# A change to a kernel

A Trainium2 kernel in raw Bass. Each change is traced through the code before it is run; then its result is given, and at the end why.

## The inputs

From the reference program:

~~~python
kernel_name = 'mk_xattn_ffn_d1_seqx_r8_43a415'
~~~

The reference program's inputs, by name, type and shape:

~~~text
x: float32 [128, 64, 128]
ctx_1024: float32 [128, 64, 128]
L0_xattn_Wq: float32 [128, 128]
L0_xattn_bq: float32 [128]
L0_xattn_Wk: float32 [128, 128]
L0_xattn_bk: float32 [128]
L0_xattn_Wv: float32 [128, 128]
L0_xattn_bv: float32 [128]
L0_xattn_Wo: float32 [128, 128]
L0_xattn_bo: float32 [128]
L0_ffn_Wr: float32 [8, 128]
L0_ffn_br: float32 [8]
L0_ffn_W1: float32 [8, 512, 128]
L0_ffn_b1: float32 [8, 512]
L0_ffn_W2: float32 [8, 128, 512]
L0_ffn_b2: float32 [8, 128]
~~~

## The kernel

This version passes the check below.

~~~python
import concourse.bass as bass
from concourse import mybir
from contextlib import ExitStack
import numpy as np
P = 128
D = 128
SEQ = 64
BATCH = 128
TOK = BATCH * SEQ
NT = TOK // P
GT = 4
NG = NT // GT
GW = GT * P
H = 16
DK = D // H
HP = H // 2
E = 8
F = 512
FC = F // P
CAP = TOK + P
NB = TOK // P + E - 1
PADS = NB - TOK // P
ROWS = E * CAP + PADS * P
KR = 4
ST = 8
NS = NT // ST
RR = 8
ID, MU, RS = D, D + 1, D + 2
RW = D + 4
WEW = F + FC + D
EPS = 1e-5
SCALE = float(1.0 / np.sqrt(np.float32(DK)))
C_ID, C_TRI, C_ONE, C_OB, C_JM, C_PREF, C_BASE, C_LIM, C_BLK, C_EPS, C_1H, C_END = np.cumsum(
    [0, P, P, P, 2 * 32, 4 * SEQ, E, E, NT, NB, 1, 8]).tolist()
(W_Q, W_K, W_V, W_BQ, W_BK, W_O, W_BV, W_BO, W_R, W_BR, W_END) = np.cumsum(
    [0, D, D, D, 1, 1, D, P, D, E, E]).tolist()
def constants():
    c = np.zeros((P, C_END), np.float32)
    p = np.arange(P)
    c[:, C_ID:C_ID + P] = np.eye(P)
    c[:, C_TRI:C_TRI + P] = p[:, None] < p[None, :]
    c[:, C_ONE:C_ONE + P] = 1
    for s in range(2):
        for r in range(2):
            a = C_OB + 32 * s + 16 * s + DK * r
            c[SEQ * r:SEQ * r + SEQ, a:a + DK] = 1
    for j in range(4):
        c[(p // DK) % 4 == j, C_JM + SEQ * j:C_JM + SEQ * (j + 1)] = 1
    c[:, C_PREF:C_PREF + E] = E - np.arange(E)
    c[:, C_BASE:C_BASE + E] = CAP * np.arange(E)
    c[:, C_LIM:C_LIM + NT] = P * np.arange(NT)
    c[:, C_BLK:C_BLK + NB] = np.arange(NB)
    c[:, C_EPS] = EPS
    c[:, C_1H:C_1H + 8] = 1.5
    pad = np.zeros((P, RW), np.float32)
    pad[:, ID] = np.full(P, TOK, np.int32).view(np.float32)
    ids = np.ascontiguousarray(np.arange(TOK, dtype=np.int32).reshape(NT, P).T)
    return c, pad, ids
M_BN = 4
M_MOM = 11
M_INV = (15, 16)
M_SEED = 12
M_CEN = 13
M_TR = 15
M_LG = 16
M_TOP = 21
M_HOT = 22
M_RANK = 22
M_POS = 23
INV_STEPS = 12
M_XR = 24
M_OUT = M_XR + 3
RK = 2 * P + ST * E
STEPS = NT - ST + M_OUT + ST
class Step:
    def __init__(self, it, r, ring):
        self.it, self.r, self.ring = it, r, ring
        self.n = it * ring + r
    def back(self, k):
        q, r = divmod(self.r - k, self.ring)
        return Step(self.it + q if q else self.it, r, self.ring)
    def turn(self, k):
        return self.it * (self.ring // k) + self.r // k + 1
    def batch(self, m):
        if self.r != m % ST:
            return None
        j = self.it - m // ST if m >= ST else self.it
        return None if isinstance(j, int) and not 0 <= j < NS else j
def need(eng, sem, value):
    if not isinstance(value, int) or value > 0:
        eng.wait_ge(sem, value)
def steps(eng, first, last, ring, body, peel=0, tail=0):
    lo = -(-max(first, peel) // ring)
    hi = (last - tail) // ring
    for n in range(first, lo * ring):
        body(Step(n // ring, n % ring, ring))
    if hi - lo > 1:
        with eng.Fori(lo, hi) as it:
            for r in range(ring):
                body(Step(it, r, ring))
    else:
        hi = lo
    for n in range(hi * ring, last):
        body(Step(n // ring, n % ring, ring))
def build(nc, x, ctxT, wts, we, w2, con, pad, ids, out):
    f32, i32 = mybir.dt.float32, mybir.dt.int32
    ALU, ACT, AX = mybir.AluOpType, mybir.ActivationFunctionType, mybir.AxisListType
    x_v = x.rearrange("(t p) d -> p t d", p=P)
    rows = nc.dram_tensor("rows", (ROWS, RW), f32).ap()
    ctx = ExitStack()
    with ctx:
        def sb(name, *shape, dt=f32):
            return ctx.enter_context(nc.sbuf_tensor(name, list(shape), dt))
        def sem(name):
            return ctx.enter_context(nc.semaphore(name))
        def sems(name, n):
            return [sem(f"{name}{i}") for i in range(n)]
        X = sb("X", P, NT, RW)
        BIG = sb("BIG", P, 3 * TOK)
        QT = BIG[:, 0:TOK]
        KT = BIG[:, TOK:2 * TOK]
        V = BIG[:, 2 * TOK:3 * TOK]
        C = sb("C", P, C_END)
        ident, tri, ones = C[:, C_ID:C_ID + P], C[:, C_TRI:C_TRI + P], C[:, C_ONE:C_ONE + P]
        W = sb("W", P, W_END)
        WQ, WK, WV, WO, BV = (W[:, a:a + D] for a in (W_Q, W_K, W_V, W_O, W_BV))
        BO = W[:, W_BO:W_BO + D]
        BQK = W[:, W_BQ:W_BQ + 2]
        WR, BR = W[:, W_R:W_R + E], W[:, W_BR:W_BR + E]
        XC = sb("XC", P, ST, D)
        X1T = sb("X1T", P, 2, 2, P)
        STAT2, MS2 = sb("STAT2", P, ST, 6), sb("MS2", P, 4, ST)
        MINUS, HALF, VAR2, Y, YY = sb("MINUS", P, ST), sb("HALF", P, ST), sb("VAR2", P, ST), sb("Y", P, ST), sb("YY", P, ST)
        LG, PREF = sb("LG", P, ST, E), sb("PREF", P, ST, E)
        TOP = sb("TOP", P, ST)
        HOT = sb("HOT", P, ST + 1, E)
        XR = sb("XR", P, 4, RW)
        BASE = sb("BASE", P, E)
        POS = sb("POS", P, ST + 1, E)
        DEST = sb("DEST", P, ST)
        STAT = sb("STAT", P, GT, 6)
        MS = sb("MS", P, 4, GT)
        MV = sb("MV", P, 2, 2, GT)
        SD = sb("SD", P, 2, GT)
        RSTD = sb("RSTD", P, GT)
        QS = sb("QS", P, KR, P)
        KJ = sb("KJ", P, 2, 2, 4, SEQ)
        KM = sb("KM", P, KR, 2, H, SEQ)
        SB = sb("SB", P, 2, H * SEQ)
        MX = sb("MX", P, 2, H)
        PT = sb("PT", P, 2, HP, P)
        XN = SB[:].rearrange("p r (t d) -> p (r t) d", d=D)[:, 0:2 * GT, :].rearrange("p (r t) d -> p r t d", r=2)
        XNT = SB[:, 1, :].rearrange("p (r w) -> p r w", r=2)
        CT = PT[:].rearrange("p r (k a) d -> p (r k) (a d)", k=2)
        VP = sb("VP", P, 2, 2, HP, 32)
        RD = sb("RD", P, P)
        OT = sb("OT", P, 2, P)
        def big(at, *shape):
            n = int(np.prod(shape))
            v = BIG[:, at:at + n]
            if len(shape) == 2:
                v = v.rearrange("p (a b) -> p a b", a=shape[0])
            if len(shape) == 3:
                v = v.rearrange("p (a b c) -> p a b c", a=shape[0], b=shape[1])
            return v, at + n
        at = 0
        PADR, at = big(at, RW)
        CMP, at = big(at, NB * E)
        TE, at = big(at, 6, E)
        TB, at = big(at, 4, NB)
        WE, at = big(at, E, WEW)
        RT, at = big(at, RR, RW)
        RN, at = big(at, 4, P)
        XT, at = big(at, 2, P)
        km = KM[:].rearrange("p r b h k -> p (r b h k)")
        W2 = km[:, 0:E * F].rearrange("p (e c d) -> p e c d", e=E, c=FC)
        WS = km[:, E * F:E * F + 4 * WEW].rearrange("p (r f) -> p r f", r=4)
        HT = SB[:, 0, :].rearrange("p (r f) -> p r f", r=2)
        YO = SB[:, 1, :].rearrange("p (r d) -> p r d", r=RR)
        assert at <= 3 * TOK
        IDS = sb("IDS", P, NT, dt=i32)
        DESTI = sb("DESTI", P, ST, dt=i32)
        TABI = sb("TABI", 1, 2, NB, dt=i32)
        CNTI = sb("CNTI", 1, E, dt=i32)
        PS = ctx.enter_context(nc.psum_tensor("PS", [P, 8 * 512], f32))
        def bank(k, n=1):
            return PS[:, 512 * k:512 * (k + n)]
        con_in, w_in, ids_in, w2_in = sem("con_in"), sem("w_in"), sem("ids_in"), sem("w2_in")
        x_in, ct_in = sems("x_in", 4), sems("ct_in", 4)
        stat_done, mv_done, sd_done, rstd_done, xn_done = (sem(n) for n in ("stat_done", "mv_done", "sd_done", "rstd_done", "xn_done"))
        xt_done, xnt_ready = sem("xt_done"), sem("xnt_ready")
        q_done, k_done, v_done = sem("q_done"), sem("k_done"), sem("v_done")
        q_kept, k_kept, v_kept = sem("q_kept"), sem("k_kept"), sem("v_kept")
        bo_mm, bo_ready, xb_done = sem("bo_mm"), sem("bo_ready"), sem("xb_done")
        zeroed = sem("zeroed")
        qs_in, km_in = sems("qs_in", KR), sems("km_in", KR)
        kj_done, vp_done = sem("kj_done"), sem("vp_done")
        s_done, mx_done, sub_done, exp_done = (sem(n) for n in ("s_done", "mx_done", "sub_done", "exp_done"))
        pt_done, pt_ready, od_done, rd_done, ot_ready = (sem(n) for n in ("pt_done", "pt_ready", "od_done", "rd_done", "ot_ready"))
        wo_done, x1_done = sem("wo_done"), sem("x1_done")
        half_done, gap_done, half2, gap2 = (sem(n) for n in ("half_done", "gap_done", "half2", "gap2"))
        stat2, mv2, inv_step, xc_done, scaled = (sem(n) for n in ("stat2", "mv2", "inv_step", "xc_done", "scaled"))
        seed_step = sem("seed_step")
        id_done, xt2_done, x1t_ready = (sem(n) for n in ("id_done", "xt2_done", "x1t_ready"))
        lgp_done, lg_ready, top_done, eq_done, pref_done, best_done, hot_done = (
            sem(n) for n in ("lgp_done", "lg_ready", "top_done", "eq_done", "pref_done", "best_done", "hot_done"))
        rank_done, zero_row, pos_done, posm_done, dest_done, desti_done = (
            sem(n) for n in ("rank_done", "zero_row", "pos_done", "posm_done", "dest_done", "desti_done"))
        base_carry = sem("base_carry")
        routed, sent, xr_ready = sems("routed", 4), sem("sent"), sem("xr_ready")
        padr_in, pads_out, pad_out = sem("padr_in"), sem("pads_out"), sem("pad_out")
        cnt_ready, tab_step, tab_ready = sem("cnt_ready"), sem("tab_step"), sem("tab_ready")
        rt_in, ws_ready, y_out = sems("rt_in", RR), sem("ws_ready"), sems("y_out", RR)
        we_in, rn_done = sem("we_in"), sem("rn_done")
        bx_done, bxt_ready, h_done, hb_done, h_ready = (sem(n) for n in ("bx_done", "bxt_ready", "h_done", "hb_done", "h_ready"))
        y_done, yx_done, yo_ready = sem("y_done"), sem("yx_done"), sem("yo_ready")
        block = ctx.enter_context(nc.Block())
        @block.sync
        def _(sp):
            def load_group(s):
                def go(before):
                    if before:
                        sp.wait_ge(stat_done, s.n - 3)
                    sp.dma_start(X[:, bass.ds(s.n * GT, GT), 0:D], x_v[:, bass.ds(s.n * GT, GT), :]).then_inc(x_in[s.r], 16)
                    if isinstance(s.n, int) and s.n == 0:
                        sp.dma_start(C[:], con).then_inc(con_in, 16)
                        sp.dma_start(W[:], wts).then_inc(w_in, 16)
                        sp.dma_start(IDS[:], ids).then_inc(ids_in, 16)
                    if before:
                        sp.wait_ge(v_done, s.n - 3)
                        sp.wait_ge(k_done, s.n - 3)
                    sp.dma_start(CT[:, s.r, :], ctxT[:, bass.ds(s.n * GW, GW)]).then_inc(ct_in[s.r], 16)
                go(not isinstance(s.n, int) or s.n >= 4)
            steps(sp, 0, NG, 4, load_group, peel=4)
            sp.wait_ge(zeroed, 2)
            sp.wait_ge(q_kept, 1)
            def spread(s):
                need(sp, s_done, s.n - KR + 1)
                sp.dma_start(QS[:, s.r, :], QT[:, bass.ds(s.n * P, P)]).then_inc(qs_in[s.r], 16)
                sp.wait_ge(kj_done, s.n + 1)
                for g in range(4):
                    r = slice(32 * g, 32 * g + 32)
                    sp.dma_start(KM[r, s.r, :, 4 * g:4 * g + 4, :], KJ[r, s.r % 2]).then_inc(km_in[s.r], 16)
            for n in range(KR):
                spread(Step(0, n, KR))
            sp.wait_ge(q_kept, NG)
            steps(sp, KR, NT, KR, spread, peel=4)
            sp.wait_ge(s_done, NT)
            sp.dma_start(W2, w2).then_inc(w2_in, 16)
            sp.wait_ge(vp_done, NT)
            for r in range(KR):
                sp.wait_ge(qs_in[r], 16 * (NT // KR))
            sp.dma_start(PADR[:], pad).then_inc(padr_in, 16)
            sp.dma_start(WE[:], we).then_inc(we_in, 16)
            sp.wait_ge(padr_in, 16)
            for k in range(PADS):
                sp.dma_start(rows[E * CAP + k * P:E * CAP + (k + 1) * P, :], PADR[:]).then_inc(pads_out, 16)
            sp.wait_ge(cnt_ready, 1)
            for e in range(E // 2):
                end = sp.value_load(CNTI[0:1, e:e + 1], min_val=0, max_val=ROWS - P)
                sp.dma_start(rows[bass.ds(end, P), :], PADR[:]).then_inc(pads_out, 16)
            sp.wait_ge(tab_ready, 1)
            sp.wait_ge(pads_out, 16 * (PADS + E))
            for q in range(4):
                sp.wait_ge(routed[q], 16 * NT // 4)
            def load_block(s):
                whole = not isinstance(s.n, int)
                if whole or s.n < NB:
                    row = sp.value_load(TABI[0:1, 0, bass.ds(s.n, 1)], min_val=0, max_val=ROWS - P)
                    need(sp, y_out[s.r], 16 * s.it)
                    sp.dma_start(RT[:, s.r, :], rows[bass.ds(row, P), :]).then_inc(rt_in[s.r], 16)
            steps(sp, 0, NB, RR, load_block, peel=RR)
        @block.gpsimd
        def _(pool):
            nc.gpsimd.memset(KM[:], 0.0).then_inc(zeroed, 1)
            nc.gpsimd.memset(VP[:], 0.0).then_inc(zeroed, 1)
            pool.wait_ge(ids_in, 16)
            nc.gpsimd.tensor_copy(X[:, :, ID:ID + 1].bitcast(i32), IDS[:].unsqueeze(2)).then_inc(id_done, 1)
            nc.gpsimd.memset(X[:, :, RS + 1:RW], 0.0).then_inc(id_done, 1)
            pool.wait_ge(bo_ready, 1)
            def add_bias(s):
                pool.wait_ge(xn_done, s.n + 1)
                g = X[:, bass.ds(s.n * GT, GT), 0:D]
                nc.gpsimd.tensor_tensor(g, g, BO.unsqueeze(1).to_broadcast([P, GT, D]), ALU.add).then_inc(xb_done, 1)
            jmask = C[:, C_JM:C_JM + 4 * SEQ].rearrange("p (j k) -> p j k", j=4)
            def copies(s):
                whole = not isinstance(s.n, int)
                b2 = s.back(2)
                if whole or b2.n >= 0:
                    pool.wait_ge(km_in[b2.r % KR], 64 * b2.turn(KR))
                for b in range(2):
                    k = KT[:, bass.ds(s.n * P + SEQ * b, SEQ)].unsqueeze(1).to_broadcast([P, 4, SEQ])
                    last = nc.gpsimd.tensor_tensor(KJ[:, s.r % 2, b], k, jmask, ALU.mult)
                last.then_inc(kj_done, 1)
            steps(pool, 0, NG - 4, 2, add_bias)
            pool.wait_ge(k_kept, 1)
            for n in range(KR):
                copies(Step(0, n, ST))
                add_bias(Step(0, NG - 4 + n, NG))
            pool.wait_ge(k_kept, NG)
            pool.wait_ge(v_kept, NG)
            pool.wait_ge(zeroed, 2)
            pool.wait_ge(id_done, 2)
            last_row, last_token = pool.to_reg(ROWS - 1), pool.to_reg(TOK - 1)
            def newton(j, first, last):
                ops = []
                for turn in range(INV_STEPS // 4):
                    end = Y[:] if turn < INV_STEPS // 4 - 1 else X[:, bass.ds(j * ST, ST), RS]
                    ops += [lambda: nc.gpsimd.tensor_tensor(YY[:], Y[:], Y[:], ALU.mult),
                            lambda: nc.gpsimd.tensor_tensor(YY[:], YY[:], HALF[:], ALU.mult),
                            lambda: nc.gpsimd.tensor_tensor(YY[:], C[:, C_1H:C_1H + ST], YY[:], ALU.subtract),
                            lambda dst=end: nc.gpsimd.tensor_tensor(dst, YY[:], Y[:], ALU.mult)]
                for k in range(first, last):
                    ops[k]().then_inc(inv_step, 1)
                    pool.wait_ge(inv_step, INV_STEPS * j + k + 1)
            def masks(s):
                whole = not isinstance(s.n, int)
                if whole or KR <= s.n < NT:
                    copies(s)
                if whole or 3 <= s.n < NT + 3:
                    t = s.back(3)
                    need(pool, od_done, t.n - 1)
                    for z in range(2):
                        dst = VP[:, t.r % 2].rearrange("p b (c z) m -> p (b c) z m", z=2)[:, :, z, 16 * z:16 * z + 16].rearrange("p g (r w) -> p g r w", w=DK)
                        v = V[:, bass.ds(t.n * P, P)].rearrange("p (g z w) -> p g z w", z=2, w=DK)[:, :, z, :].unsqueeze(2).to_broadcast([P, 8, 2, DK])
                        own = C[:, C_OB:C_OB + 16].rearrange("p (r w) -> p r w", w=DK).unsqueeze(1).to_broadcast([P, 8, 2, DK])
                        last = nc.gpsimd.tensor_tensor(dst, v, own, ALU.mult)
                    last.then_inc(vp_done, 1)
                j = s.batch(M_OUT)
                if j is not None:
                    pool.wait_ge(dest_done, j + 1)
                    for q in range(4):
                        need(pool, routed[q], 16 * (ST // 4) * j)
                    pool.sem_inc(sent, 1)
                    nc.gpsimd.tensor_copy(DESTI[:], DEST[:]).then_inc(desti_done, 1)
                    pool.wait_ge(desti_done, j + 1)
                    pool.sem_inc(sent, 1)
                j = s.batch(M_INV[0])
                if j is not None:
                    pool.wait_ge(seed_step, 4 * j + 4)
                    newton(j, 0, 6)
                j = s.batch(M_INV[1])
                if j is not None:
                    newton(j, 6, INV_STEPS)
                for t in range(ST):
                    j = s.batch(M_OUT + t)
                    if j is not None:
                        pool.wait_ge(xr_ready, j * ST + t + 1)
                        pool.sem_inc(sent, 1)
                        nc.gpsimd.indirect_dma_start(
                            out=rows, out_offset=bass.IndirectOffsetOnAxis(ap=DESTI[:, t:t + 1], axis=0),
                            in_=XR[:, t % 4, :], in_offset=None,
                            bounds_check=last_row, oob_is_err=False).then_inc(routed[t % 4], 16)
            steps(pool, 0, STEPS, ST, masks, peel=32, tail=STEPS - NT)
            def home(s):
                pool.wait_ge(yo_ready, s.n + 1)
                pool.sem_inc(sent, 1)
                nc.gpsimd.indirect_dma_start(
                    out=out, out_offset=bass.IndirectOffsetOnAxis(ap=RT[:, s.r, ID:ID + 1].bitcast(i32), axis=0),
                    in_=YO[:, s.r, :], in_offset=None, bounds_check=last_token, oob_is_err=False).then_inc(y_out[s.r], 16)
            steps(pool, 0, NB, RR, home)
            for r in range(RR):
                pool.wait_ge(y_out[r], 16 * len(range(r, NB, RR)))
        @block.scalar
        def _(act):
            act.wait_ge(con_in, 16)
            act.wait_ge(w_in, 16)
            def root(n, dst, src, slots, mv, sd, rstd):
                need(act, rstd, n + 1 - slots)
                act.wait_ge(mv, n + 1)
                nc.scalar.activation(dst, src, ACT.Sqrt, bias=C[:, C_EPS:C_EPS + 1]).then_inc(sd, 1)
            def keep(t):
                whole = not isinstance(t.n, int)
                if whole or t.n < NG:
                    root(t.n, SD[:, t.r, :], MV[:, t.r, 1, :], 2, mv_done, sd_done, rstd_done)
                if not whole and t.n < 1:
                    return
                s = t.back(1)
                act.wait_ge(xt_done, s.n + 1)
                need(act, q_done, s.n - 1)
                nc.scalar.copy(XNT[:, s.r, :], bank(s.r)).then_inc(xnt_ready, 1)
                act.wait_ge(k_done, s.n + 1)
                nc.scalar.activation(KT[:, bass.ds(s.n * GW, GW)], bank(4 + s.r), ACT.Identity, bias=BQK[:, 1:2]).then_inc(k_kept, 1)
                act.wait_ge(q_done, s.n + 1)
                nc.scalar.activation(QT[:, bass.ds(s.n * GW, GW)], bank(2 + s.r), ACT.Identity, bias=BQK[:, 0:1]).then_inc(q_kept, 1)
            steps(act, 0, NG + 1, 2, keep, peel=4, tail=1)
            def softmax(s):
                whole = not isinstance(s.n, int)
                for i in range(4):
                    j = s.batch(M_CEN + i)
                    if j is not None:
                        act.wait_ge(mv2, j + 1)
                        need(act, xt2_done, 4 * j - 3 + i)
                        for t in (2 * i, 2 * i + 1):
                            last = nc.scalar.activation(XC[:, t, :], X[:, bass.ds(j * ST + t, 1), 0:D].rearrange("p a d -> p (a d)"),
                                                        ACT.Identity, bias=MINUS[:, t:t + 1])
                        last.then_inc(xc_done, 1)
                for i in range(4):
                    j = s.batch(M_TR + 1 + i)
                    if j is not None:
                        act.wait_ge(xt2_done, 4 * j + i + 1)
                        need(act, lgp_done, 4 * j + i - 1)
                        nc.scalar.copy(X1T[:, i % 2].rearrange("p t d -> p (t d)"), bank(7)[:, 0:2 * P]).then_inc(x1t_ready, 1)
                for t in range(ST):
                    j = s.batch(M_XR + t)
                    if j is not None:
                        turn = 2 * j + t // 4
                        need(act, routed[t % 4], 16 * turn)
                        act.wait_ge(inv_step, INV_STEPS * (j + 1))
                        nc.scalar.copy(XR[:, t % 4, :], X[:, bass.ds(j * ST + t, 1), :].rearrange("p a w -> p (a w)")).then_inc(xr_ready, 1)
                if whole or s.n < NT:
                    act.wait_ge(sub_done, s.n + 1)
                    nc.scalar.activation(SB[:, s.r % 2, :], SB[:, s.r % 2, :], ACT.Exp, scale=SCALE).then_inc(exp_done, 1)
                if whole or 1 <= s.n < NT + 1:
                    b = s.back(1)
                    act.wait_ge(pt_done, b.n + 1)
                    need(act, od_done, b.n - 1)
                    nc.scalar.copy(PT[:, b.r % 2].rearrange("p a b -> p (a b)"), bank(4, 2)).then_inc(pt_ready, 1)
            steps(act, 0, STEPS, ST, softmax, peel=32, tail=STEPS - NT)
            act.wait_ge(padr_in, 16)
            act.wait_ge(cnt_ready, 1)
            for e in range(E // 2, E):
                end = act.value_load(CNTI[0:1, e:e + 1], min_val=0, max_val=ROWS - P)
                act.dma_start(rows[bass.ds(end, P), :], PADR[:]).then_inc(pads_out, 16)
            act.wait_ge(we_in, 16)
            act.wait_ge(tab_ready, 1)
            def ffn(s):
                whole = not isinstance(s.n, int)
                if whole or 1 <= s.n < NB + 1:
                    b = s.back(1)
                    act.wait_ge(bx_done, b.n + 1)
                    need(act, h_done, b.n - 1)
                    nc.scalar.copy(XT[:, b.r % 2, :], bank(b.r % 2)[:, 0:P]).then_inc(bxt_ready, 1)
                if whole or s.n < NB:
                    need(act, h_done, s.n - 3)
                    need(act, yx_done, s.n - 3)
                    ex = act.value_load(TABI[0:1, 1, bass.ds(s.n, 1)], min_val=0, max_val=E - 1)
                    nc.scalar.copy(WS[:, s.r % 4, :], WE[:, bass.ds(ex, 1), :].rearrange("p e f -> p (e f)")).then_inc(ws_ready, 1)
                if whole or s.n >= 2:
                    b = s.back(2)
                    act.wait_ge(hb_done, b.n + 1)
                    nc.scalar.activation(HT[:, b.r % 2, :], HT[:, b.r % 2, :], ACT.Relu).then_inc(h_ready, 1)
            steps(act, 0, NB + 2, RR, ffn, peel=RR, tail=2)
        @block.vector
        def _(dve):
            def moments(n, st, ms, mean, minus, var, half, gap, mv, var_read):
                m0, m1, v0, v1 = (st[:, :, k] for k in (1, 4, 2, 5))
                need(dve, mv, n)
                nc.vector.tensor_tensor(ms[:, 0, :], m0, m1, ALU.add)
                nc.vector.tensor_tensor(ms[:, 1, :], v0, v1, ALU.add)
                nc.vector.tensor_tensor(ms[:, 2, :], m0, m1, ALU.subtract).then_inc(half, 1)
                dve.wait_ge(half, n + 1)
                need(dve, *var_read)
                nc.vector.tensor_scalar(mean, ms[:, 0, :], 0.5, None, ALU.mult)
                if minus is not None:
                    nc.vector.tensor_scalar(minus, ms[:, 0, :], -0.5, None, ALU.mult)
                nc.vector.scalar_tensor_tensor(ms[:, 3, :], ms[:, 2, :], 0.25, ms[:, 2, :], ALU.mult, ALU.mult).then_inc(gap, 1)
                dve.wait_ge(gap, n + 1)
                nc.vector.scalar_tensor_tensor(var, ms[:, 1, :], 1.0 / D, ms[:, 3, :], ALU.mult, ALU.add).then_inc(mv, 1)
            def inverse(n, inv, root, sd, rstd, done):
                need(dve, done, n)
                dve.wait_ge(sd, n + 1)
                nc.vector.reciprocal(inv, root).then_inc(rstd, 1)
                dve.wait_ge(rstd, n + 1)
            def normalise(dst, src, mean, inv):
                return nc.vector.tensor_scalar(dst, src, mean, inv, ALU.subtract, ALU.mult)
            def stage1(s):
                whole = not isinstance(s.n, int)
                if whole or s.n < NG:
                    dve.wait_ge(x_in[s.r], 16 * (s.it + 1))
                    xg = X[:, bass.ds(s.n * GT, GT), 0:D]
                    need(dve, half_done, s.n)
                    for t in range(GT):
                        last = nc.vector.bn_stats(STAT[:, t, :], xg[:, t, :])
                    last.then_inc(stat_done, 1)
                    dve.wait_ge(stat_done, s.n + 1)
                    need(dve, xn_done, s.n - 1)
                    moments(s.n, STAT, MS, MV[:, s.r % 2, 0, :], None, MV[:, s.r % 2, 1, :], half_done, gap_done, mv_done, (sd_done, s.n - 1))
                if whole or 1 <= s.n < NG + 1:
                    b = s.back(1)
                    need(dve, xt_done, b.n - 1)
                    xb = X[:, bass.ds(b.n * GT, GT), 0:D]
                    inverse(b.n, RSTD[:], SD[:, b.r % 2, :], sd_done, rstd_done, xn_done)
                    for t in range(GT):
                        last = normalise(XN[:, b.r % 2, t, :], xb[:, t, :], MV[:, b.r % 2, 0, t:t + 1], RSTD[:, t:t + 1])
                    last.then_inc(xn_done, 1)
                if not whole and s.n == 1:
                    dve.wait_ge(w_in, 16)
                    dve.wait_ge(bo_mm, 1)
                    nc.vector.tensor_tensor(BO, bank(7)[:, 0:D], BO, ALU.add).then_inc(bo_ready, 1)
                if not whole and s.n < 2:
                    return
                b = s.back(2)
                dve.wait_ge(v_done, b.n + 1)
                nc.vector.tensor_copy(V[:, bass.ds(b.n * GW, GW)], bank(6 + b.r % 2)).then_inc(v_kept, 1)
            steps(dve, 0, NG + 2, 4, stage1, peel=4, tail=2)
            nc.vector.memset(HOT[:, ST, :], 0.0).then_inc(zero_row, 1)
            nc.vector.tensor_copy(BASE[:], C[:, C_BASE:C_BASE + E]).then_inc(base_carry, 1)
            def stage3_early(s):
                j = s.batch(M_TOP)
                if j is not None:
                    need(dve, dest_done, j)
                    need(dve, hot_done, j)
                    dve.wait_ge(lgp_done, 4 * j + 4)
                    dve.wait_ge(inv_step, INV_STEPS * (j + 1))
                    nc.vector.tensor_tensor(PREF[:], bank(7)[:, 2 * P:2 * P + ST * E].rearrange("p (t e) -> p t e", e=E),
                                            X[:, bass.ds(j * ST, ST), RS:RS + 1].to_broadcast([P, ST, E]), ALU.mult).then_inc(scaled, 1)
                    dve.wait_ge(scaled, j + 1)
                    nc.vector.tensor_tensor(LG[:], PREF[:], BR.unsqueeze(1).to_broadcast([P, ST, E]), ALU.add).then_inc(lg_ready, 1)
                    dve.wait_ge(lg_ready, j + 1)
                    nc.vector.tensor_reduce(TOP[:], LG[:], axis=AX.X, op=ALU.max).then_inc(top_done, 1)
                    dve.wait_ge(top_done, j + 1)
                    nc.vector.tensor_tensor(PREF[:], LG[:], TOP[:].unsqueeze(2).to_broadcast([P, ST, E]), ALU.is_ge).then_inc(eq_done, 1)
                j = s.batch(M_HOT)
                if j is not None:
                    dve.wait_ge(eq_done, j + 1)
                    nc.vector.tensor_tensor(LG[:], PREF[:], C[:, C_PREF:C_PREF + E].unsqueeze(1).to_broadcast([P, ST, E]), ALU.mult).then_inc(pref_done, 1)
                    dve.wait_ge(pref_done, j + 1)
                    nc.vector.tensor_reduce(TOP[:], LG[:], axis=AX.X, op=ALU.max).then_inc(best_done, 1)
                    dve.wait_ge(best_done, j + 1)
                    need(dve, rank_done, j)
                    need(dve, posm_done, j)
                    nc.vector.tensor_tensor(HOT[:, 0:ST, :], LG[:], TOP[:].unsqueeze(2).to_broadcast([P, ST, E]), ALU.is_ge).then_inc(hot_done, 1)
                j = s.batch(M_POS)
                if j is not None:
                    dve.wait_ge(rank_done, j + 1)
                    dve.wait_ge(base_carry, j + 1)
                    dve.wait_ge(hot_done, j + 1)
                    need(dve, posm_done, j)
                    nc.vector.tensor_tensor(POS[:], bank(7)[:, RK:RK + (ST + 1) * E].rearrange("p (t e) -> p t e", e=E),
                                            BASE[:].unsqueeze(1).to_broadcast([P, ST + 1, E]), ALU.add).then_inc(pos_done, 1)
                    dve.wait_ge(pos_done, j + 1)
                    nc.vector.tensor_copy(BASE[:], POS[:, ST, :]).then_inc(base_carry, 1)
                    nc.vector.tensor_tensor(LG[:], POS[:, 0:ST, :], HOT[:, 0:ST, :], ALU.mult).then_inc(posm_done, 1)
                    dve.wait_ge(posm_done, j + 1)
                    need(dve, desti_done, j)
                    nc.vector.tensor_reduce(DEST[:], LG[:], axis=AX.X, op=ALU.add).then_inc(dest_done, 1)
            def stage2(s):
                whole = not isinstance(s.n, int)
                stage3_early(s)
                if whole or 3 <= s.n < NT + 3:
                    b = s.back(3)
                    dve.wait_ge(wo_done, b.n + 1)
                    xt = X[:, bass.ds(b.n, 1), 0:D].rearrange("p a d -> p (a d)")
                    nc.vector.tensor_tensor(xt, bank(6)[:, 0:128], xt, ALU.add).then_inc(x1_done, 1)
                if whole or s.n < NT:
                    sc = bank(2 * (s.r % 2), 2).rearrange("p (h k) -> p h k", h=H)
                    need(dve, sub_done, s.n - 1)
                    dve.wait_ge(s_done, s.n + 1)
                    nc.vector.tensor_reduce(MX[:, s.r % 2, :], sc, axis=AX.X, op=ALU.max).then_inc(mx_done, 1)
                    dve.wait_ge(mx_done, s.n + 1)
                    need(dve, pt_done, s.n - 1)
                    nc.vector.tensor_tensor(SB[:, s.r % 2].rearrange("p (h k) -> p h k", h=H), sc,
                                            MX[:, s.r % 2, :].unsqueeze(2).to_broadcast([P, H, SEQ]), ALU.subtract).then_inc(sub_done, 1)
                if whole or 2 <= s.n < NT + 2:
                    b = s.back(2)
                    need(dve, ot_ready, b.n)
                    if whole:
                        dve.wait_ge(x1_done, s.n - 3)
                    dve.wait_ge(od_done, b.n + 1)
                    nc.vector.reciprocal(RD[:], bank(6)[:, 128:256]).then_inc(rd_done, 1)
                    dve.wait_ge(rd_done, b.n + 1)
                    need(dve, wo_done, b.n - 1)
                    nc.vector.tensor_tensor(OT[:, b.r % 2, :], bank(6)[:, 0:128], RD[:], ALU.mult).then_inc(ot_ready, 1)
                stage3_late(s)
            def stage3_late(s):
                for t in range(ST):
                    j = s.batch(M_BN + t)
                    if j is not None:
                        if isinstance(s.n, int):
                            dve.wait_ge(x1_done, j * ST + t + 1)
                        x1 = X[:, bass.ds(j * ST + t, 1), 0:D].rearrange("p a d -> p (a d)")
                        nc.vector.bn_stats(STAT2[:, t, :], x1).then_inc(stat2, 1)
                j = s.batch(M_MOM)
                if j is not None:
                    dve.wait_ge(stat2, ST * j + ST)
                    need(dve, xc_done, 4 * j)
                    moments(j, STAT2, MS2, X[:, bass.ds(j * ST, ST), MU], MINUS[:], VAR2[:], half2, gap2, mv2, (inv_step, INV_STEPS * j))
                j = s.batch(M_SEED)
                if j is not None:
                    dve.wait_ge(mv2, j + 1)
                    for k, op in enumerate((
                            lambda: nc.vector.tensor_scalar(VAR2[:], VAR2[:], EPS, None, ALU.add),
                            lambda: nc.vector.tensor_scalar(YY[:].bitcast(i32), VAR2[:].bitcast(i32), 1, None, ALU.logical_shift_right),
                            lambda: nc.vector.tensor_scalar(Y[:].bitcast(i32), YY[:].bitcast(i32), -1.0, float(0x5f3759df), ALU.mult, ALU.add),
                            lambda: nc.vector.tensor_scalar(HALF[:], VAR2[:], 0.5, None, ALU.mult))):
                        op().then_inc(seed_step, 1)
                        dve.wait_ge(seed_step, 4 * j + k + 1)
            dve.wait_ge(xb_done, NG)
            steps(dve, 0, STEPS, ST, stage2, peel=24, tail=STEPS - NT)
            for r in range(KR):
                dve.wait_ge(qs_in[r], 16 * (NT // KR))
            dve.wait_ge(vp_done, NT)
            dve.wait_ge(base_carry, NS + 1)
            nc.vector.tensor_copy(CNTI[:], BASE[0:1, :]).then_inc(cnt_ready, 1)
            made = [0]
            def link(ins):
                made[0] += 1
                ins.then_inc(tab_step, 1)
                dve.wait_ge(tab_step, made[0])
            def row(k):
                return TE[0:1, k, :]
            link(nc.vector.tensor_tensor(row(0), BASE[0:1, :], C[0:1, C_BASE:C_BASE + E], ALU.subtract))
            cm = CMP[0:1, 0:E * NT].rearrange("p (e m) -> p e m", e=E)
            link(nc.vector.tensor_tensor(cm, row(0).unsqueeze(2).to_broadcast([1, E, NT]),
                                         C[0:1, C_LIM:C_LIM + NT].unsqueeze(1).to_broadcast([1, E, NT]), ALU.is_gt))
            link(nc.vector.tensor_reduce(row(1), cm, axis=AX.X, op=ALU.add))
            src, dst = 1, 2
            for d in (1, 2, 4):
                link(nc.vector.tensor_copy(TE[0:1, dst, 0:d], TE[0:1, src, 0:d]))
                link(nc.vector.tensor_tensor(TE[0:1, dst, d:E], TE[0:1, src, d:E], TE[0:1, src, 0:E - d], ALU.add))
                src, dst = dst, dst + 1
            past = CMP[0:1, :].rearrange("p (i e) -> p i e", e=E)
            link(nc.vector.tensor_tensor(past, C[0:1, C_BLK:C_BLK + NB].unsqueeze(2).to_broadcast([1, NB, E]),
                                         row(src).unsqueeze(1).to_broadcast([1, NB, E]), ALU.is_ge))
            link(nc.vector.tensor_reduce(TB[0:1, 0, :], past, axis=AX.X, op=ALU.add))
            link(nc.vector.tensor_tensor(past, past, row(1).unsqueeze(1).to_broadcast([1, NB, E]), ALU.mult))
            link(nc.vector.tensor_reduce(TB[0:1, 1, :], past, axis=AX.X, op=ALU.add))
            link(nc.vector.tensor_tensor(TB[0:1, 2, :], C[0:1, C_BLK:C_BLK + NB], TB[0:1, 1, :], ALU.subtract))
            link(nc.vector.tensor_scalar(TB[0:1, 1, :], TB[0:1, 0, :], float(CAP), None, ALU.mult))
            link(nc.vector.scalar_tensor_tensor(TB[0:1, 3, :], TB[0:1, 2, :], float(P), TB[0:1, 1, :], ALU.mult, ALU.add))
            link(nc.vector.tensor_copy(TABI[:, 0, :], TB[0:1, 3, :]))
            link(nc.vector.tensor_scalar(TB[0:1, 2, :], TB[0:1, 0, :], float(E - 1), None, ALU.min))
            nc.vector.tensor_copy(TABI[:, 1, :], TB[0:1, 2, :]).then_inc(tab_ready, 1)
            def ffn(s):
                whole = not isinstance(s.n, int)
                if whole or s.n < NB:
                    need(dve, bx_done, s.n - 3)
                    dve.wait_ge(rt_in[s.r], 16 * (s.it + 1))
                    nc.vector.tensor_scalar(RN[:, s.r % 4, :], RT[:, s.r, 0:D], RT[:, s.r, MU:MU + 1], RT[:, s.r, RS:RS + 1],
                                            ALU.subtract, ALU.mult).then_inc(rn_done, 1)
                if whole or 2 <= s.n < NB + 2:
                    b = s.back(2)
                    dve.wait_ge(h_done, b.n + 1)
                    need(dve, y_done, b.n - 1)
                    nc.vector.tensor_tensor(HT[:, b.r % 2, :].rearrange("p (c t) -> p c t", c=FC),
                                            bank(2 + b.r % 2).rearrange("p (c t) -> p c t", c=FC),
                                            WS[:, b.r % 4, F:F + FC].unsqueeze(2).to_broadcast([P, FC, P]),
                                            ALU.add).then_inc(hb_done, 1)
                if whole or s.n >= 3:
                    b = s.back(3)
                    need(dve, y_out[b.r], 16 * b.it)
                    dve.wait_ge(y_done, b.n + 1)
                    nc.vector.tensor_tensor(YO[:, b.r, :], bank(4 + b.r % 2)[:, 0:D],
                                            WS[:, b.r % 4, F + FC:WEW], ALU.add).then_inc(yx_done, 1)
                    dve.wait_ge(yx_done, b.n + 1)
                    nc.vector.tensor_tensor(YO[:, b.r, :], YO[:, b.r, :], RT[:, b.r, 0:D], ALU.add).then_inc(yo_ready, 1)
            steps(dve, 0, NB + 3, RR, ffn, peel=RR, tail=3)
        @block.tensor
        def _(pe):
            pe.wait_ge(con_in, 16)
            pe.wait_ge(w_in, 16)
            nc.tensor.matmul(bank(7)[:, 0:D], BV, WO, start=True, stop=True).then_inc(bo_mm, 1)
            def stage1(s):
                whole = not isinstance(s.n, int)
                pe.wait_ge(xn_done, s.n + 1)
                need(pe, xnt_ready, s.n - 1)
                for t in range(GT):
                    last = nc.tensor.transpose(bank(s.r % 2)[:, t * P:(t + 1) * P], XN[:, s.r % 2, t, :], ident)
                last.then_inc(xt_done, 1)
                pe.wait_ge(ct_in[s.r], 16 * (s.it + 1))
                need(pe, k_kept, s.n - 1)
                nc.tensor.matmul(bank(4 + s.r % 2), WK, CT[:, s.r, :], start=True, stop=True).then_inc(k_done, 1)
                need(pe, v_kept, s.n - 1)
                if isinstance(s.n, int) and s.n == 1:
                    pe.wait_ge(bo_ready, 1)
                for b in range(2 * GT):
                    for r in range(2):
                        h = slice(SEQ * r, SEQ * r + SEQ)
                        last = nc.tensor.matmul(bank(6 + s.r % 2)[h, b * SEQ:(b + 1) * SEQ], CT[:, s.r, b * SEQ:(b + 1) * SEQ],
                                                WV[:, h], start=True, stop=True)
                last.then_inc(v_done, 1)
                pe.wait_ge(xnt_ready, s.n + 1)
                need(pe, q_kept, s.n - 1)
                nc.tensor.matmul(bank(2 + s.r % 2), WQ, XNT[:, s.r % 2, :], start=True, stop=True).then_inc(q_done, 1)
            steps(pe, 0, NG, 4, stage1, peel=4)
            pe.wait_ge(q_kept, NG)
            pe.wait_ge(v_kept, NG)
            ob = C[:, C_OB:C_OB + 64].rearrange("p (s m) -> p s m", s=2)
            def project(b):
                pe.wait_ge(ot_ready, b.n + 1)
                nc.tensor.matmul(bank(6)[:, 0:128], OT[:, b.r % 2, :], WO, start=True, stop=True).then_inc(wo_done, 1)
            def stage2(s):
                whole = not isinstance(s.n, int)
                if whole or s.n < NT:
                    pe.wait_ge(qs_in[s.r % KR], 16 * s.turn(KR))
                    pe.wait_ge(km_in[s.r % KR], 64 * s.turn(KR))
                    need(pe, sub_done, s.n - 1)
                    for half in range(2):
                        for b in range(2):
                            if half and b and (whole or s.n >= 3):
                                project(s.back(3))
                            q = QS[:, s.r % KR, SEQ * b:SEQ * b + SEQ]
                            k = KM[:, s.r % KR, b, 8 * half:8 * half + 8, :]
                            last = nc.tensor.matmul(bank(2 * (s.r % 2) + half)[SEQ * b:SEQ * b + SEQ, :], q, k, start=True, stop=True)
                    last.then_inc(s_done, 1)
                elif s.n < NT + 3:
                    project(s.back(3))
                if whole or 1 <= s.n < NT + 1:
                    b1 = s.back(1)
                    pe.wait_ge(exp_done, b1.n + 1)
                    need(pe, pt_ready, b1.n)
                    for hp in range(HP):
                        last = nc.tensor.transpose(bank(4, 2)[:, hp * P:(hp + 1) * P], SB[:, b1.r % 2, hp * P:(hp + 1) * P], ident)
                    last.then_inc(pt_done, 1)
                if whole or 2 <= s.n < NT + 2:
                    b2 = s.back(2)
                    pe.wait_ge(pt_ready, b2.n + 1)
                    pe.wait_ge(vp_done, b2.n + 1)
                    need(pe, x1_done, b2.n)
                    for b in range(2):
                        for z in range(2):
                            for c in range(4):
                                nc.tensor.matmul(bank(6)[32 * c:32 * c + 32, SEQ * b:SEQ * b + SEQ],
                                                 VP[:, b2.r % 2, b, 2 * c + z, :], PT[:, b2.r % 2, 2 * c + z, SEQ * b:SEQ * b + SEQ],
                                                 start=z == 0, stop=z == 1)
                    for z in range(2):
                        for c in range(4):
                            last = nc.tensor.matmul(bank(6)[32 * c:32 * c + 32, P:2 * P], ob[:, z, :],
                                                    PT[:, b2.r % 2, 2 * c + z, :], start=z == 0, stop=z == 1)
                    last.then_inc(od_done, 1)
                for i in range(4):
                    j = s.batch(M_LG + i)
                    if j is not None:
                        pe.wait_ge(x1t_ready, 4 * j + i + 1)
                        for t in range(2):
                            at = 2 * P + (2 * i + t) * E
                            last = nc.tensor.matmul(bank(7)[:, at:at + E], X1T[:, i % 2, t, :], WR, start=True, stop=True)
                        last.then_inc(lgp_done, 1)
                for i in range(4):
                    j = s.batch(M_TR + i)
                    if j is not None:
                        pe.wait_ge(xc_done, 4 * j + i + 1)
                        need(pe, x1t_ready, 4 * j + i)
                        if i == 0:
                            need(pe, pos_done, j)
                        for t in range(2):
                            last = nc.tensor.transpose(bank(7)[:, t * P:(t + 1) * P], XC[:, 2 * i + t, :], ident)
                        last.then_inc(xt2_done, 1)
                j = s.batch(M_RANK)
                if j is not None:
                    pe.wait_ge(hot_done, j + 1)
                    sums = bank(7)[:, RK:RK + (ST + 1) * E]
                    nc.tensor.matmul(sums, tri, HOT[:].rearrange("p t e -> p (t e)"), start=True, stop=False)
                    for t in range(ST):
                        last = nc.tensor.matmul(sums[:, (t + 1) * E:].rearrange("p (t e) -> p t e", e=E), ones,
                                                HOT[:, t:t + 1, :].to_broadcast([P, ST - t, E]), start=False, stop=t == ST - 1)
                    last.then_inc(rank_done, 1)
            pe.wait_ge(zero_row, 1)
            steps(pe, 0, STEPS, ST, stage2, peel=24, tail=STEPS - NT)
            pe.wait_ge(sub_done, NT)
            pe.wait_ge(pt_ready, NT)
            pe.wait_ge(w2_in, 16)
            pe.wait_ge(tab_ready, 1)
            def transpose_rows(s):
                whole = not isinstance(s.n, int)
                pe.wait_ge(rn_done, s.n + 1)
                need(pe, bxt_ready, s.n - 1)
                nc.tensor.transpose(bank(s.r % 2)[:, 0:P], RN[:, s.r % 4, :], ident).then_inc(bx_done, 1)
            def ffn(s):
                whole = not isinstance(s.n, int)
                if whole or s.n >= 2:
                    ex = pe.value_load(TABI[0:1, 1, bass.ds(s.back(2).n, 1)], min_val=0, max_val=E - 1)
                if whole or s.n < NB:
                    transpose_rows(s)
                if whole or 1 <= s.n < NB + 1:
                    b = s.back(1)
                    pe.wait_ge(bxt_ready, b.n + 1)
                    pe.wait_ge(ws_ready, b.n + 1)
                    need(pe, hb_done, b.n - 1)
                    for c in range(FC):
                        last = nc.tensor.matmul(bank(2 + b.r % 2)[:, c * P:(c + 1) * P], WS[:, b.r % 4, c * P:(c + 1) * P],
                                                XT[:, b.r % 2, :], start=True, stop=True)
                    last.then_inc(h_done, 1)
                if whole or s.n >= 2:
                    b = s.back(2)
                    pe.wait_ge(h_ready, b.n + 1)
                    need(pe, yx_done, b.n - 1)
                    for c in range(FC):
                        w = W2[:, bass.ds(ex, 1), c, :].rearrange("p a d -> p (a d)")
                        last = nc.tensor.matmul(bank(4 + b.r % 2)[:, 0:D], HT[:, b.r % 2, c * P:(c + 1) * P], w,
                                                start=c == 0, stop=c == FC - 1)
                    last.then_inc(y_done, 1)
            steps(pe, 0, NB + 2, RR, ffn, peel=RR, tail=2)
def kernel(x, ctx_1024, L0_xattn_Wq, L0_xattn_bq, L0_xattn_Wk, L0_xattn_bk, L0_xattn_Wv, L0_xattn_bv,
           L0_xattn_Wo, L0_xattn_bo, L0_ffn_Wr, L0_ffn_br, L0_ffn_W1, L0_ffn_b1, L0_ffn_W2, L0_ffn_b2):
    import concourse.bacc as bacc
    from concourse.bass_utils import run_bass_kernel_spmd
    def lay(a):
        return np.ascontiguousarray(a)
    con, pad, ids = constants()
    n = np.asarray
    arrays = {
        "x": lay(n(x).reshape(TOK, D)),
        "ctxT": lay(n(ctx_1024).reshape(TOK, D).T),
        "wts": lay(np.concatenate([
            n(L0_xattn_Wq).T, n(L0_xattn_Wk).T,
            n(L0_xattn_Wv).reshape(HP, 2, DK, D).transpose(3, 1, 0, 2).reshape(D, D),
            n(L0_xattn_bq)[:, None], n(L0_xattn_bk)[:, None], n(L0_xattn_Wo).T,
            np.broadcast_to(n(L0_xattn_bv)[:, None], (D, P)), np.broadcast_to(n(L0_xattn_bo)[None], (P, D)),
            n(L0_ffn_Wr).T, np.broadcast_to(n(L0_ffn_br)[None], (P, E))], axis=1)),
        "we": lay(np.concatenate([n(L0_ffn_W1).transpose(2, 0, 1), n(L0_ffn_b1).reshape(E, FC, P).transpose(2, 0, 1),
                                  np.broadcast_to(n(L0_ffn_b2)[None], (P, E, D))], axis=2)),
        "w2": lay(n(L0_ffn_W2).reshape(E, D, FC, P).transpose(3, 0, 2, 1)),
        "con": con, "pad": pad, "ids": ids,
    }
    nc = bacc.Bacc("TRN2", target_bir_lowering=False, num_devices=1)
    args = [nc.dram_tensor("in_" + k, a.shape, mybir.dt.from_np(a.dtype), kind="ExternalInput").ap()
            for k, a in arrays.items()]
    out = nc.dram_tensor("out", (TOK, D), mybir.dt.float32, kind="ExternalOutput").ap()
    build(nc, *args, out)
    r = run_bass_kernel_spmd(nc, [{"in_" + k: a for k, a in arrays.items()}], core_ids=[0])
    return r.results[0]["out"].reshape(BATCH, SEQ, D)
~~~

## The check

Each version is built for the chip and then run in the instruction-level simulator with its race detector on. The run must end, and the outputs must be finite and agree with the reference within bounds. A version can fail by a data race, a semaphore race, a deadlock, NaN or inf, wrong values, a read of memory that it has not written, or a refusal by the build. The simulator fills memory that was never written with NaN and refuses most reads of bytes that still belong to an earlier tile. The race detector takes semaphore waits and drains, with what follows from them, as order. Queue order serves between TensorE's matmuls and transposes, except in the row-tile case below; on another engine it does not order a compute instruction's write after an earlier compute instruction's read, whatever the distance. It also counts as data races, when nothing orders them, two engines on one PSUM bank and 32-partition quadrant, reads included; two matmuls from different row tiles of one tiling mode into one bank and quadrant; and two Pool instructions in which different Q7 cores both read or both write the same 16 partitions, the cores being counted from each operand's start partition. A wait on an engine's compute instruction covers its earlier compute instructions. Most reads of SBUF or PSUM bytes last written under another tensor's name are refused, padding included.

## Change 1, to the kernel above

~~~diff
--- before.py
+++ after.py
@@ -128,7 +128,7 @@
         BQK = W[:, W_BQ:W_BQ + 2]
         WR, BR = W[:, W_R:W_R + E], W[:, W_BR:W_BR + E]
         XC = sb("XC", P, ST, D)
-        X1T = sb("X1T", P, 2, 2, P)
+        X1T = sb("X1T", P, 4, 2, P)
         STAT2, MS2 = sb("STAT2", P, ST, 6), sb("MS2", P, 4, ST)
         MINUS, HALF, VAR2, Y, YY = sb("MINUS", P, ST), sb("HALF", P, ST), sb("VAR2", P, ST), sb("Y", P, ST), sb("YY", P, ST)
         LG, PREF = sb("LG", P, ST, E), sb("PREF", P, ST, E)
@@ -214,6 +214,8 @@
         we_in, rn_done = sem("we_in"), sem("rn_done")
         bx_done, bxt_ready, h_done, hb_done, h_ready = (sem(n) for n in ("bx_done", "bxt_ready", "h_done", "hb_done", "h_ready"))
         y_done, yx_done, yo_ready = sem("y_done"), sem("yx_done"), sem("yo_ready")
+        def tr_bank(j, i):
+            return i if isinstance(j, int) and j == NS - 1 else 7
         block = ctx.enter_context(nc.Block())
         @block.sync
         def _(sp):
@@ -256,17 +258,18 @@
             for k in range(PADS):
                 sp.dma_start(rows[E * CAP + k * P:E * CAP + (k + 1) * P, :], PADR[:]).then_inc(pads_out, 16)
             sp.wait_ge(cnt_ready, 1)
-            for e in range(E // 2):
+            for e in range(E):
                 end = sp.value_load(CNTI[0:1, e:e + 1], min_val=0, max_val=ROWS - P)
                 sp.dma_start(rows[bass.ds(end, P), :], PADR[:]).then_inc(pads_out, 16)
             sp.wait_ge(tab_ready, 1)
             sp.wait_ge(pads_out, 16 * (PADS + E))
-            for q in range(4):
-                sp.wait_ge(routed[q], 16 * NT // 4)
             def load_block(s):
                 whole = not isinstance(s.n, int)
                 if whole or s.n < NB:
                     row = sp.value_load(TABI[0:1, 0, bass.ds(s.n, 1)], min_val=0, max_val=ROWS - P)
+                    if isinstance(s.n, int) and s.n == 0:
+                        for q in range(4):
+                            sp.wait_ge(routed[q], 16 * NT // 4)
                     need(sp, y_out[s.r], 16 * s.it)
                     sp.dma_start(RT[:, s.r, :], rows[bass.ds(row, P), :]).then_inc(rt_in[s.r], 16)
             steps(sp, 0, NB, RR, load_block, peel=RR)
@@ -399,8 +402,8 @@
                     j = s.batch(M_TR + 1 + i)
                     if j is not None:
                         act.wait_ge(xt2_done, 4 * j + i + 1)
-                        need(act, lgp_done, 4 * j + i - 1)
-                        nc.scalar.copy(X1T[:, i % 2].rearrange("p t d -> p (t d)"), bank(7)[:, 0:2 * P]).then_inc(x1t_ready, 1)
+                        need(act, lgp_done, 4 * j - 3 + i)
+                        nc.scalar.copy(X1T[:, i].rearrange("p t d -> p (t d)"), bank(tr_bank(j, i))[:, 0:2 * P]).then_inc(x1t_ready, 1)
                 for t in range(ST):
                     j = s.batch(M_XR + t)
                     if j is not None:
@@ -417,11 +420,6 @@
                     need(act, od_done, b.n - 1)
                     nc.scalar.copy(PT[:, b.r % 2].rearrange("p a b -> p (a b)"), bank(4, 2)).then_inc(pt_ready, 1)
             steps(act, 0, STEPS, ST, softmax, peel=32, tail=STEPS - NT)
-            act.wait_ge(padr_in, 16)
-            act.wait_ge(cnt_ready, 1)
-            for e in range(E // 2, E):
-                end = act.value_load(CNTI[0:1, e:e + 1], min_val=0, max_val=ROWS - P)
-                act.dma_start(rows[bass.ds(end, P), :], PADR[:]).then_inc(pads_out, 16)
             act.wait_ge(we_in, 16)
             act.wait_ge(tab_ready, 1)
             def ffn(s):
@@ -677,6 +675,11 @@
             pe.wait_ge(q_kept, NG)
             pe.wait_ge(v_kept, NG)
             ob = C[:, C_OB:C_OB + 64].rearrange("p (s m) -> p s m", s=2)
+            def feature_major(j, i):
+                pe.wait_ge(xc_done, 4 * j + i + 1)
+                for t in range(2):
+                    last = nc.tensor.transpose(bank(tr_bank(j, i))[:, t * P:(t + 1) * P], XC[:, 2 * i + t, :], ident)
+                last.then_inc(xt2_done, 1)
             def project(b):
                 pe.wait_ge(ot_ready, b.n + 1)
                 nc.tensor.matmul(bank(6)[:, 0:128], OT[:, b.r % 2, :], WO, start=True, stop=True).then_inc(wo_done, 1)
@@ -725,18 +728,21 @@
                         pe.wait_ge(x1t_ready, 4 * j + i + 1)
                         for t in range(2):
                             at = 2 * P + (2 * i + t) * E
-                            last = nc.tensor.matmul(bank(7)[:, at:at + E], X1T[:, i % 2, t, :], WR, start=True, stop=True)
+                            last = nc.tensor.matmul(bank(7)[:, at:at + E], X1T[:, i, t, :], WR, start=True, stop=True)
                         last.then_inc(lgp_done, 1)
                 for i in range(4):
                     j = s.batch(M_TR + i)
-                    if j is not None:
-                        pe.wait_ge(xc_done, 4 * j + i + 1)
-                        need(pe, x1t_ready, 4 * j + i)
-                        if i == 0:
-                            need(pe, pos_done, j)
-                        for t in range(2):
-                            last = nc.tensor.transpose(bank(7)[:, t * P:(t + 1) * P], XC[:, 2 * i + t, :], ident)
-                        last.then_inc(xt2_done, 1)
+                    if j is None or (isinstance(j, int) and j == NS - 1):
+                        continue
+                    need(pe, x1t_ready, 4 * j + i)
+                    if i == 0:
+                        need(pe, pos_done, j)
+                    feature_major(j, i)
+                j = s.batch(M_TR)
+                if isinstance(j, int) and j == NS - 1:
+                    pe.wait_ge(sub_done, NT)
+                    for i in range(4):
+                        feature_major(j, i)
                 j = s.batch(M_RANK)
                 if j is not None:
                     pe.wait_ge(hot_done, j + 1)
~~~

### Trace

1. Hunks, in order.
 - `X1T` grows from 2 to 4 slots of [2, P].
 - `tr_bank(j, i)` is new: bank `i` for the integer batch j = NS-1 = 7, else bank 7.
 - SP issues all E = 8 tail pads, and its `routed` waits move inside `load_block` at n = 0.
 - ACT copies into `X1T[:, i]` from `tr_bank`, and its `lgp_done` value becomes 4j-3+i.
 - ACT loses its pad half and the waits `padr_in` and `cnt_ready`.
 - PE gains `feature_major`, and logits read `X1T[:, i]`.
 - For j = 7, PE issues all four transpose pairs at once after `sub_done` NT, without the `x1t_ready` and `pos_done` waits.

2. Does `X1T` still fit? It grows by 2048 bytes per partition, so the total is formed.
 - X 33792, BIG 98304, C 3456 and W 3144 give 138696.
 - XC 4096 and X1T 4096 give 146888.
 - STAT2, MS2, the five [P, ST] tiles, LG, PREF, TOP and HOT add 1312, giving 148200. XR 2112 gives 150312.
 - BASE, POS, DEST, STAT, MS, MV, SD and RSTD add 624, giving 150936.
 - QS 2048, KJ 4096, KM 32768 and SB 8192 give 198040.
 - MX 128, PT 8192, VP 4096, RD 512 and OT 1024 give 211992.
 - IDS, DESTI, TABI and CNTI add 888, giving 212880.
 The Trainium skill's SBUF page leaves about 208 KiB = 212992 bytes after the descriptor scratch. Rounding each tensor up to 32 bytes adds 24 (W), 16 (RSTD) and 8 (TABI), giving 212928. It fits by 64 bytes.

3. Are the new `X1T` slots reused safely? Slot i of batch j was last read by the logits of batch j-1, number 4(j-1)+i+1 = 4j-3+i, which is exactly the awaited count. For j = 0 the values -3..0 need no wait. For j = 3 and i = 2 the value is 11, the logits of batch 2, slot 2. The reader waits `x1t_ready` 4j+i+1. Closed.

4. SP pads. `pads_out` gets PADS + 8 increments of 16, and SP waits 16 * (PADS + E). `padr_in` is awaited before the first pad and `cnt_ready` before the first `CNTI` load. ACT still waits `tab_ready`, which DVE increments after `cnt_ready`, before it writes `WS`. The counts agree.

5. The moved `routed` waits. `peel=RR` makes n = 0 an unrolled integer step, so the four waits for 16 * 16 = 256 stand before the first `rows` load. Only a `TABI` load passes ahead of them, and that follows `tab_ready`. The pad rows start at each expert's end, beyond the routed rows, so they do not meet. Closed.

6. When does the special branch run? `s.batch(15)` needs r = 7 and gives j = it - 1. PE loops it = 3..7, where j is at most 6, and j = 7 falls at n = 71, unrolled. The loop over `M_TR + i` skips j = 7 at n = 71..74.

7. Can the branch deadlock? At n = 71 PE waits `xc_done` 29..32. ACT produces them at n = 69, 70, 71 and 72. The last needs `xt2_done` 28, from PE n = 66, and within ACT's n = 72 it stands ahead of the first `X1T` copy. ACT's XR copy at n = 71 (t = 7, j = 5) needs `routed[3]` at 16 * 11, which Pool issues at its n = 70 after `dest_done` 6, from DVE n = 63. None of these needs PE past n = 71. It progresses.

8. Banks 0..3. Their last attention readers are DVE's maximum and subtraction of steps 62 and 63, and `sub_done` 64 covers both. ACT copies bank i after `xt2_done` 28+i+1, with no rewrite until the FFN. `transpose_rows` reuses bank 0 after PE has waited `x1t_ready` 29..32 for the logits. The new banks are ordered.

9. The dropped waits also protected bank 7. Which bank 7 accesses of batch 7 remain on PE? At n = 72 PE waits `x1t_ready` 29 and then issues `nc.tensor.matmul(bank(7)[:, at:at + E], X1T[:, i, t, :], WR, ...)` with at = 256, over all 128 partitions. Before the change, these logits came behind transpose 0 of the same batch, and so behind `need(pe, pos_done, 7)`.

10. Who else touches bank 7 then? Batch 6 has `M_POS` = 23, so at DVE n = 71 the line `nc.vector.tensor_tensor(POS[:], bank(7)[:, RK:RK + (ST + 1) * E]...` reads columns from RK = 320 and increments `pos_done` to 7. It waits for `rank_done` 7 from PE n = 70, so it runs about when PE passes n = 71. The columns differ, but the bank and all four quadrants are the same; the Trainium skill's PSUM page says a different address in the same bank and quadrant still collides.

11. Does another chain order that read before the logits?
 - PE's waits on DVE in stage 2 up to there are `hot_done` 7 (DVE n = 70), `ot_ready` 64 (n = 65), `sub_done` 64 (n = 63), `pos_done` 6 (n = 63) and `x1_done`. All precede the read in DVE's program.
 - PE's `x1t_ready` 29 leads to ACT's copy and `xt2_done` 29, then back to PE and `xc_done` 29, then ACT and `mv2` 8. DVE increments `mv2` to 8 at n = 67, again earlier.
 - ACT's `inv_step` value before that copy is 72, and its `routed` waits reach batch 5 only, whose `dest_done` 6 comes from DVE n = 63. The XR copy of batch 6 stands after the copy within n = 72, and its values (`inv_step` 84, `routed[0]` 192) do not pass `pos_done` 7 either.
 - PE next waits on a later DVE point at n = 78, `hot_done` 8, after all four logit pairs.
 In the other direction, DVE's read waits only for `rank_done` 7, `base_carry` 7, `hot_done` 7 and `posm_done` 6, all before the logits. Nothing orders the pair.

12. Do batches 0..6 keep the order? Their transpose 0 still has `need(pe, pos_done, j)` ahead of the logits, and each logit pair lies between `x1t_ready` waits that keep ACT's read of bank 7 apart. Only the last batch is exposed.

13. Weighing. Space, slots, pads, routing waits, progress and banks 0..3 all close. The remaining fault is PE's batch 7 logit writes against DVE's batch 6 `POS` read in bank 7, same quadrants, with no semaphore path either way. The detector counts that as a data race on any schedule, since it goes by waits and not by time. The tight space total is the only rival. The forecast is a data race of the PSUM bank kind.

Verdict before the run: it fails with a data race (chance of passing: 6 in 100).

### Result

The version was refused by the build.

~~~text
AssertionError: ran out of SBUF while allocating tensor TABI (dt.int32[1, 2, 71]); need 568B, have 512B (base=228832, top=229344)
  line 817, in kernel: build(nc, *args, out)
  line 183, in build: TABI = sb("TABI", 1, 2, NB, dt=i32)
  line 113, in sb: return ctx.enter_context(nc.sbuf_tensor(name, list(shape), dt))
~~~

## Trying a fix

Step 2 found space, wrongly. The message gives `TABI` 512 bytes between base 228832 and top 229344; it needs 568. Step 2's sizes, rounded, give 212320 before `TABI`; with 16384 of scratch that is 128 below base, and top lies 32 below 229376. Both are likely reservations. Doubling `X1T` added the 2048 bytes that set it off. `TABI` and `CNTI` round to 576 + 32 = 608, so at least 96 must be freed. `STAT` (96) and `MS` (64) serve only stage 1, while `STAT2` and `MS2` serve only stage 2, so views free 160 and keep four `X1T` slots. Steps 9 to 11 also hold: batch 7's logits need `pos_done` 7 before bank 7, and the first logit pair is where that order is required.

~~~diff
--- before.py
+++ after.py
@@ -139,6 +139,6 @@
         POS = sb("POS", P, ST + 1, E)
         DEST = sb("DEST", P, ST)
-        STAT = sb("STAT", P, GT, 6)
-        MS = sb("MS", P, 4, GT)
+        STAT = STAT2[:, 0:GT, :]
+        MS = MS2[:, :, 0:GT]
         MV = sb("MV", P, 2, 2, GT)
         SD = sb("SD", P, 2, GT)
@@ -726,4 +726,6 @@
                     j = s.batch(M_LG + i)
                     if j is not None:
+                        if i == 0 and isinstance(j, int) and j == NS - 1:
+                            need(pe, pos_done, j)
                         pe.wait_ge(x1t_ready, 4 * j + i + 1)
                         for t in range(2):
~~~

`TABI` then starts at 228672 with 672 bytes, so 608 fit with 64 spare. DVE's waits on `half_done` and, through ACT, `sd_done` 16 put the last stage 1 uses of the shared bytes before batch 0 of stage 2. PE's new wait at n = 72 needs DVE n = 71, which needs only `rank_done` 7 from PE n = 70, so no cycle forms. The risks left are an uncounted reservation and a further race hidden until now. Chance of passing: 86 in 100.

The patched version passed the check.

The patched version passes, so the views free enough space and the added order causes no deadlock; it was not run on a chip. The patch cures the refusal. No run tested the `pos_done` wait alone, so that race rests on the code alone. That the missing 128 and 32 bytes are reservations remains a guess. PE's last logits now wait for DVE; the wait could also stand in the special branch at n = 71.

## Why change 1 failed

Every SBUF tensor must fit in what the builder actually leaves, and the build's message is what gives that limit. The SBUF page's "≈208 KiB" is only approximate: if 16384 bytes of scratch lie below them, the message's base and top leave the tensors here 160 bytes fewer than 212992. Before the change, `X1T` had two slots and took 2048 bytes less, so the last tensors still fitted.

On a chip. The build refuses this version, so no program exists and nothing reaches a chip.

The trace in hindsight. Step 2 went wrong: "It fits by 64 bytes." Its rounded total of 212928 is right. It took the page's "≈208 KiB", which the step itself calls "about", as exactly 212992 and closed on a margin far smaller than the precision of that figure. The exact limit was not printed before the run, but the word "about" and the 64 bytes were there to show that the step could not close.

Step 13 repeats the error where it counts space in "Space, slots, pads, routing waits, progress and banks 0..3 all close". It names the total as the only rival yet forecasts the other fault, which only the race detector could report, in a simulator run that needs the build to pass first.

Steps 9 to 11 recount correctly from the code: PE's batch 7 logits and DVE's batch 6 `POS` read share bank 7 with no order between them. The patched version puts `need(pe, pos_done, j)` before the first logits of the last batch and so does not have it.

To carry over. When a change adds or enlarges an SBUF tensor and the rounded total comes within a few hundred bytes of the page's approximate 208 KiB, treat the space as not settled, since the builder's exact limit may be lower, and weigh a build refusal before a race, which can show only once the build has passed.
